# A change to a kernel

A Trainium2 kernel in Tile for eight cores. Each change is traced through the code before it is run; then its result is given, and at the end why.

## The inputs

From the reference program:

~~~python
kernel_name = 'mk_conv_preact_d2_conv_nhwc512_r4_dd1042'
_drawn_inputs = setup_float32
def setup_float32(seed: int=0):
    np.random.seed(seed)
    _w = jnp.asarray
    def _rec_inputs():
        import jax
        import jax.numpy as jnp
        _gk = jax.random.key(0)
        x = -0.0002091 + 1 * jax.random.normal(jax.random.fold_in(_gk, 1), (16, 28, 28, 128), jnp.float32)
        return x
    x = _rec_inputs()
    def _L0_conv_setup():
        import jax, jax.numpy as jnp
        import numpy as np
        from jax import lax
        NUM_GROUPS = 32
        key = jax.random.key(0)
        kx, kw = jax.random.split(key)
        B, H, Wd, Cin = (16, 28, 28, 128)
        filters = 128
        x = jax.random.normal(kx, (B, H, Wd, Cin), dtype=jnp.float32)
        W = jax.random.normal(kw, (3, 3, Cin // NUM_GROUPS, filters), dtype=jnp.float32) * 0.05
        return {'x': x, 'W': W}
    _L0_conv_all = _L0_conv_setup()
    _L0_conv_in = {k: v for k, v in _L0_conv_all.items() if k in ('W',)}
    del _L0_conv_all
    def _L1_conv_setup():
        import jax, jax.numpy as jnp
        import numpy as np
        DIM = 128
        HEADS = 16
        HEAD_DIM = DIM // HEADS
        K = 7
        R = (K - 1) // 2
        SCALE = HEAD_DIM ** (-0.5)
        key = jax.random.key(0)
        k0, k1, k2, k3 = jax.random.split(key, 4)
        x = jax.random.normal(k0, (8, 56, 56, DIM), jnp.float32)
        w_qkv = jax.random.normal(k1, (DIM, 3 * DIM), jnp.float32) * 0.02
        b_qkv = jnp.zeros((3 * DIM,), jnp.float32)
        rpb = jax.random.normal(k2, (HEADS, 2 * K - 1, 2 * K - 1), jnp.float32) * 0.02
        w_proj = jax.random.normal(k3, (DIM, DIM), jnp.float32) * 0.02
        b_proj = jnp.zeros((DIM,), jnp.float32)
        return {'x': x, 'w_qkv': w_qkv, 'b_qkv': b_qkv, 'rpb': rpb, 'w_proj': w_proj, 'b_proj': b_proj}
    _L1_conv_all = _L1_conv_setup()
    _L1_conv_in = {k: v for k, v in _L1_conv_all.items() if k in ('w_qkv', 'b_qkv', 'rpb', 'w_proj', 'b_proj')}
    del _L1_conv_all
    return {'x': x, 'L0_conv_W': _L0_conv_in['W'], 'L1_conv_w_qkv': _L1_conv_in['w_qkv'], 'L1_conv_b_qkv': _L1_conv_in['b_qkv'], 'L1_conv_rpb': _L1_conv_in['rpb'], 'L1_conv_w_proj': _L1_conv_in['w_proj'], 'L1_conv_b_proj': _L1_conv_in['b_proj']}
def setup_float32(seed=0):
    import zlib
    import numpy as np
    out = dict(_drawn_inputs(seed))
    spreads = {'L1_conv_b_qkv': (0.0, 0.416), 'L1_conv_b_proj': (0.0, 0.1)}
    factors = {'L1_conv_w_qkv': 8.0, 'L1_conv_rpb': 8.0, 'L1_conv_w_proj': 2.697}
    for name, (base, spread) in spreads.items():
        noise = np.random.default_rng([zlib.crc32(name.encode()), seed]).standard_normal(out[name].shape)
        drawn = base * np.exp(spread * noise) if base else spread * noise
        out[name] = jnp.asarray(drawn.astype(out[name].dtype))
    for name, factor in factors.items():
        out[name] = (out[name] * factor).astype(out[name].dtype)
    return out
def setup_inputs():
    return {k: jnp.asarray(v).astype(jnp.bfloat16) for k, v in setup_float32(0).items()}
~~~

## The kernel

This version passes the check below. Lines that stand in the diff are not repeated here, as marked.

~~~python
import numpy as np
import ml_dtypes
import concourse.bass as bass
import concourse.tile as tile
from concourse import mybir
from concourse.libnrt import (
    TRN2_NUM_CORES_PER_NODE,
    PhysicalAddress,
    get_dma_mask_from_physical,
    logical_to_physical_core_id,
)
BF = mybir.dt.bfloat16
F32 = mybir.dt.float32
ACT = mybir.ActivationFunctionType
OP = mybir.AluOpType
SCALE = 8.0 ** -0.5
IOFF = 44
IW = 188
NK = 121
BANDS = [(0, 8, 0, 0), (8, 4, 5, 1), (12, 4, 9, 1), (16, 4, 13, 1), (20, 8, 17, 2)]
NQ = [8, 4, 8]
SLOTS = [
    [(0, 0)],
    [(0, 1), (0, 2)],
    [(0, 4)],
    [(0, 3), (1, 0)],
    [(1, 1), (1, 2), (1, 3), (2, 1)],
    [(1, 4), (2, 0)],
    [(2, 2), (2, 3), (3, 1), (3, 2)],
    [(2, 4), (3, 0)],
    [(3, 4), (4, 1)],
    [(4, 0)],
    [(4, 2), (4, 3)],
    [(4, 4)],
    [(3, 3)],
]
BLOCKS = [(0, 8), (8, 13)]
PIECES = [(0, 448), (448, 336)]
def input_shard_spec():
    return {"x": (("core_a", "core_b", "hbm"), None, None, None)}
def _start(t, q):
    return max(0, q - 3) if t == 0 else (q if t == 1 else min(q, 4))
def _shift(t, q):
    return 6 - q if t == 0 else 3 - q
def _consts():
    c = np.zeros((128, 0), np.float32)
    where = {}
    def put(name, a):
        nonlocal c
        full = np.zeros((128, a.shape[1]), np.float32)
        full[: a.shape[0]] = a
        where[name] = (c.shape[1], a.shape[1])
        c = np.concatenate([c, full], axis=1)
# ... lines 54 to 68 stand in the diff
    for t in range(3):
        for q in range(NQ[t]):
            s = _start(t, q)
            cm[:, off] = (kc >= s) & (kc < s + 7)
            off += 1
    put("cm", cm)
    for lo in range(7):
        base = 0 if lo < 3 else (2 if lo < 5 else 4)
        m = np.zeros((99, IW))
        for r in range(99):
            dh = r // 11 + base
# ... lines 80 to 92 stand in the diff
        for d in range(8):
            sel[r, s, 32 * g + 8 * j + d] = 1
    put("sel", sel.reshape(128, 1024))
    return c.astype(ml_dtypes.bfloat16), where
def kernel(tc, ins, outs):
    nc = tc.nc
    x, W = ins["x"], ins["L0_conv_W"]
    wqkv, bqkv = ins["L1_conv_w_qkv"], ins["L1_conv_b_qkv"]
    rpb, wproj, bproj = ins["L1_conv_rpb"], ins["L1_conv_w_proj"], ins["L1_conv_b_proj"]
    out = outs[0]
    carr, where = _consts()
    cdram = nc.inline_tensor(carr, name="ctab")
    gdram = nc.inline_tensor(
        (np.equal.outer(np.arange(128) // 4, np.arange(128) // 4) * 0.25).astype(np.float32), name="gtab"
    )
# ... lines 108 to 198 stand in the diff
            q = nr * nq
            ps = psS.tile([128, 2, 512], F32, name="es", tag="S")
            for r in range(nr):
                dsh = _shift(rt, r)
                lo = _start(rt, r) + dsh
                k = 0 if lo < 3 else (1 if lo < 5 else 2)
                s = IOFF + 11 * (dsh - 2 * k)
                l = C(f"i{lo}", 99)[:, s : s + 121]
                for hh in range(2):
                    o = ps[0:NK, hh, 0 : 8 * q].rearrange("p (h q) -> p h q", q=q)[:, :, r * nq : r * nq + nq]
                    c0 = coff[t] + hh * 8 * nq
                    nc.tensor.matmul(o, l, tT[k][0:99, c0 : c0 + 8 * nq], start=True, stop=True)
            e = cp.tile([128, 16, q], BF, name=f"E{rt}{t}")
            nc.scalar.copy(e[0:NK].rearrange("p (a h) q -> p a (h q)", a=2), ps[0:NK, :, 0 : 8 * q])
            ET[rt, t] = e
        def gn(src, outs_, eps):
            st = wp.tile([128, 2, 6], F32, name="st")
            for h in range(2):
# ... lines 217 to 227 stand in the diff
            nc.vector.tensor_tensor(sq[:], gs[:, 0:1], gs[:, 0:1], OP.mult)
            ve = wp.tile([128, 1], F32, name="ve")
            nc.vector.scalar_tensor_tensor(ve[:], gs[:, 1:2], eps, sq[:], OP.add, OP.subtract)
            rs = wp.tile([128, 1], F32, name="rs")
            nc.gpsimd.tensor_tensor(rs[:], ve[:], mhalf[:], OP.pow)
            for dst, ln in outs_:
                nc.vector.tensor_scalar(dst, ln, gs[:, 0:1], rs[:], OP.subtract, OP.mult)
        xT, x1, xn2, kT, qb, at, xs = [], [], [], [], [], [], []
        for i in range(2):
            xT.append(cp.tile([128, 784], BF, name=f"xT{i}"))
            x1.append(cp.tile([128, 784], BF, name=f"x1{i}"))
            xn2.append(cp.tile([128, 28, 28], BF, name=f"xn2{i}"))
            kT.append(cp.tile([128, 5, 308], BF, name=f"kT{i}"))
            xs.append(cp.tile([128, 5, 28, 11], BF, name=f"xs{i}"))
            qb.append(cp.tile([128, 8, 28, 28], BF, name=f"qb{i}"))
            at.append(cp.tile([128, 28, 28], BF, name=f"at{i}"))
        def pre1(i):
            pt = psW.tile([128, 7, 112], BF, name="xtp", tag="w")
            for k in range(7):
# ... lines 247 to 280 stand in the diff
                nc.tensor.matmul(pq[:], wq[:, 0:128], xn2[i][:, sl, :], start=True, stop=True)
                nc.scalar.activation(
                    qT[:, 392 * h : 392 * h + 392],
                    pq[:].rearrange("c a b -> c (a b)"),
                    ACT.Identity,
                    bias=bqf[:, 0:1],
                    scale=SCALE,
                )
            for h in range(8):
# ... lines 290 to 298 stand in the diff
                    r, c = tiles[a + u]
                    kr, kc = BANDS[r][2], BANDS[c][2]
                    nc.tensor.matmul(
                        pv[0:NK, u, :],
                        xs[i][:, c].rearrange("c a b -> c (a b)")[:, 11 * kr : 11 * kr + NK],
                        wq[:, 256:384],
                        start=True,
                        stop=True,
                    )
                dst = bass.AP(
                    vm[i].tensor if hasattr(vm[i], "tensor") else vm[i][:].tensor,
                    vm[i][0:NK, a].offset,
                    [vm[i][0:NK].ap[0], [128, 4 * n], [40, 4], [1, 8]],
                )
                src = pv[0:NK, 0:n, :].rearrange("p t (g j d) -> p (t g) j d", j=4, d=8)
                nc.scalar.copy(dst, src)
        brow = cp.tile([1, 128], BF, name="brow")
        def make_brow():
# ... lines 317 to 393 stand in the diff
            nc.vector.tensor_copy(Rb[:], R[:])
            nq = 64 * (ns - 1) + (16 if ns < 8 else 64)
            Os = wp.tile([128, 512], BF, name="Os")
            nc.scalar.copy(Os[:, 0:nq], O[:, 0:nq])
            pr = psW.tile([128, 512], F32, name="pr", tag="w")
            for s in range(ns):
                nc.tensor.matmul(
                    pr[:, 64 * s : 64 * s + 64],
                    C("sel")[:, 128 * s : 128 * s + 128],
                    Rb[:],
                    start=True,
# ... lines 405 to 422 stand in the diff
            po = psW.tile([112, 4, 128], F32, name="po", tag="w")
            a2 = at[i][:].rearrange("c a b -> c (a b)")[:, t0 : t0 + n].rearrange("c (p k) -> c p k", k=k)
            x2 = x1[i][:, t0 : t0 + n].rearrange("c (p k) -> c p k", k=k)
            for u in range(k):
                nc.tensor.matmul(po[:, u, :], a2[:, :, u], wpj[:], start=True, stop=False)
                nc.tensor.matmul(po[:, u, :], x2[:, :, u], C("ident"), start=False, stop=False)
# ... lines 429 to 462 stand in the diff
                        sem = cc.sems[2 * i + b]
                        ov = out.rearrange("(r i) h w c -> i r (h w) c", i=2)[i][:, t0 : t0 + n, :].rearrange(
                            "r (p k) c -> p r (k c)", k=k
                        )
                        if rank:
                            dst_phys = logical_to_physical_core_id(
                                arm.logical - rank, arm.node_id_4, trn_type="TRN2"
                            )
                            pa = PhysicalAddress.from_phys(dst_phys)
                            mask = get_dma_mask_from_physical(arm.pa.phys, dst_phys)
                            cc.remote_dma(
                                land[:, rank, cs],
                                res[:, cs],
                                remote_sem=sem,
                                pid=pa.pnc,
                                routing_id=pa.rid,
                                dma_engine_mask=mask,
                            )
                        else:
                            inc = 0
                            for r in range(1, 8):
# ... lines 484 to 490 stand in the diff
~~~

## The check

Each version is built for the chip and then run in the instruction-level simulator with its race detector on. The run must end, and the outputs must be finite and agree with the reference within bounds. A version can fail by a data race, a semaphore race, a deadlock, NaN or inf, wrong values, a read of memory that it has not written, or a refusal by the build. The simulator fills memory that was never written with NaN and refuses most reads of bytes that still belong to an earlier tile. Tile gives a tile its slot at its first write; tiles of one tag take their slots in the order in which the code first writes them, while other ready work may be reordered; a deadlock over slots is found when the kernel is built.

## Change 1, to the kernel above

~~~diff
--- before.py
+++ after.py
@@ -54,15 +54,16 @@
     p = np.arange(128)
     put("ident", np.eye(128))
     put("blk", (p[:, None] // 4 == p[None, :] // 4).astype(np.float32))
+    put("rep", (np.arange(4)[:, None] == p[None, :] % 4).astype(np.float32))
     put("qm", ((p[:, None] // 8) % 8 == np.arange(8)[None, :]).astype(np.float32))
     put("one", np.ones((128, 128)))
-    z = np.zeros((128, 63))
-    z[:, 31] = 1
-    put("z", z)
-    zr = np.zeros((128, 4, 32))
-    for j in range(4):
-        zr[:, j, 16 + j :: 4] = 1
-    put("zr", zr.reshape(128, 128))
+    ts = np.zeros((117, 11, 99))
+    for sh in range(-4, 7):
+        for m in range(99):
+            b = m % 11 + sh
+            if 0 <= b < 13:
+                ts[m // 11 * 13 + b, sh + 4, m] = 1
+    put("ts", ts.reshape(117, 1089))
     cm = np.zeros((99, 20))
     kc = np.arange(99) % 11
     off = 0
@@ -80,13 +81,13 @@
             if lo <= dh <= lo + 6:
                 m[r, r + IOFF] = 1
         put(f"i{lo}", m)
-    ts = np.zeros((117, 11, 99))
-    for sh in range(-4, 7):
-        for m in range(99):
-            b = m % 11 + sh
-            if 0 <= b < 13:
-                ts[m // 11 * 13 + b, sh + 4, m] = 1
-    put("ts", ts.reshape(117, 1089))
+    z = np.zeros((128, 63))
+    z[:, 31] = 1
+    put("z", z)
+    zr = np.zeros((128, 4, 32))
+    for j in range(4):
+        zr[:, j, 16 + j :: 4] = 1
+    put("zr", zr.reshape(128, 128))
     sel = np.zeros((128, 8, 128))
     for r in range(128):
         g, s, j = r // 32, (r % 32) // 4, r % 4
@@ -108,91 +109,103 @@
     with (
         tc.tile_pool(name="const", bufs=1) as cp,
         tc.tile_pool(name="work", bufs=2) as wp,
-        tc.tile_pool(name="pp", bufs=3) as pp,
+        tc.tile_pool(name="pp", bufs=5) as pp,
         tc.tile_pool(name="psS", bufs=2, space=bass.MemoryType.PSUM) as psS,
         tc.tile_pool(name="psO", bufs=1, space=bass.MemoryType.PSUM) as psO,
         tc.tile_pool(name="psW", bufs=2, space=bass.MemoryType.PSUM) as psW,
     ):
         land = cp.tile([112, 8, 14 * 128], BF, name="land")
         res = cp.tile([112, 14 * 128], BF, name="res")
-        xt = []
-        for i in range(2):
-            t = cp.tile([112, 7, 128], BF, name=f"xt{i}")
-            nc.sync.dma_start(out=t[:], in_=x[i].rearrange("h w c -> (h w) c").rearrange("(p k) c -> p k c", k=7))
-            xt.append(t)
         nconst = carr.shape[1]
         ct = cp.tile([128, nconst], BF, name="ct")
         def C(name, rows=128):
             o, n = where[name]
             return ct[0:rows, o : o + n]
-        split = where["i0"][0]
-        nc.scalar.dma_start(out=ct[:, 0:split], in_=cdram[:, 0:split])
+        e1, e2 = where["ts"][0], where["i0"][0]
+        xt = []
+        for i in range(2):
+            xt.append(cp.tile([112, 7, 128], BF, name=f"xt{i}"))
         rp = cp.tile([16, 169], BF, name="rp")
-        nc.scalar.dma_start(out=rp[:], in_=rpb.rearrange("n a b -> n (a b)"))
         gm = cp.tile([128, 128], F32, name="gm")
-        nc.scalar.dma_start(out=gm[:], in_=gdram[:, :])
-        wc = cp.tile([128, 9, 128], BF, name="wc")
-        wsrc = W.rearrange("a b i o -> i (a b) o")
-        for g in range(32):
-            eng = nc.gpsimd if g % 2 else nc.sync
-            eng.dma_start(out=wc[4 * g : 4 * g + 4], in_=wsrc)
-        nc.scalar.dma_start(out=ct[:, split:], in_=cdram[:, split:])
+        w4 = cp.tile([4, 9, 128], BF, name="w4")
         wq = cp.tile([128, 384], BF, name="wq")
+        wpj = cp.tile([128, 128], BF, name="wpj")
+        bq = cp.tile([128, 3], BF, name="bq")
+        bp = cp.tile([1, 128], BF, name="bp")
+        def ldx(i):
+            nc.sync.dma_start(
+                out=xt[i][:], in_=x[i].rearrange("h w c -> (h w) c").rearrange("(p k) c -> p k c", k=7)
+            )
+        ldx(0)
+        nc.scalar.dma_start(out=ct[:, 0:e1], in_=cdram[:, 0:e1])
+        nc.gpsimd.dma_start(out=rp[:], in_=rpb.rearrange("n a b -> n (a b)"))
+        nc.scalar.dma_start(out=w4[:], in_=W.rearrange("a b i o -> i (a b) o"))
+        nc.sync.dma_start(out=gm[:], in_=gdram[:, :])
+        nc.sync.dma_start(out=ct[:, e1:e2], in_=cdram[:, e1:e2])
+        nc.scalar.dma_start(out=ct[:, e2:], in_=cdram[:, e2:])
+        ldx(1)
         nc.sync.dma_start(out=wq[:], in_=wqkv[:, :])
-        wpj = cp.tile([128, 128], BF, name="wpj")
+        nc.sync.dma_start(out=bq[:], in_=bqkv.rearrange("(a p) -> p a", p=128))
         nc.sync.dma_start(out=wpj[:], in_=wproj[:, :])
-        bq = cp.tile([128, 3], BF, name="bq")
-        nc.gpsimd.dma_start(out=bq[:], in_=bqkv.rearrange("(a p) -> p a", p=128))
-        bp = cp.tile([1, 128], BF, name="bp")
         nc.sync.dma_start(out=bp[:], in_=bproj.rearrange("(a p) -> a p", a=1))
-        vm = []
+        xnp, vm = [], []
         for i in range(2):
-            t = cp.tile([128, 25, 4, 4, 32], BF, name=f"vm{i}")
-            nc.gpsimd.memset(t[:].rearrange("p t g j c -> p (t g j c)").bitcast(mybir.dt.uint32), 0)
-            vm.append(t)
-        xnp = []
+            xnp.append(cp.tile([128, 30, 30], BF, name=f"xnp{i}"))
+            vm.append(cp.tile([128, 25, 4, 4, 32], BF, name=f"vm{i}"))
+        mhalf = cp.tile([128, 1], F32, name="mhalf")
+        nc.gpsimd.memset(mhalf[:], -0.5)
         for i in range(2):
-            t = cp.tile([128, 30, 30], BF, name=f"xnp{i}")
-            nc.gpsimd.memset(t[:].rearrange("p a b -> p (a b)").bitcast(mybir.dt.uint32), 0)
-            xnp.append(t)
-        mhalf = cp.tile([128, 1], F32, name="mhalf")
-        nc.vector.memset(mhalf[:], -0.5)
+            nc.gpsimd.memset(xnp[i][:].rearrange("p a b -> p (a b)").bitcast(mybir.dt.uint32), 0)
+        def zero_vm(i):
+            for r in range(5):
+                nc.gpsimd.memset(
+                    vm[i][:, 5 * r : 5 * r + 5].rearrange("p t g j c -> p (t g j c)").bitcast(mybir.dt.uint32), 0
+                )
         wd = cp.tile([128, 9, 128], BF, name="wd")
-        nc.vector.tensor_tensor(wd[:], wc[:], C("blk").unsqueeze(1).broadcast_to([128, 9, 128]), OP.mult)
+        def make_wd():
+            for a in range(3):
+                pw = psW.tile([128, 3, 128], F32, name="pw", tag="w")
+                nc.tensor.matmul(
+                    pw[:], C("rep", 4), w4[:, 3 * a : 3 * a + 3, :], start=True, stop=True
+                )
+                nc.vector.tensor_tensor(
+                    wd[:, 3 * a : 3 * a + 3, :], pw[:], C("blk").unsqueeze(1).broadcast_to([128, 3, 128]), OP.mult
+                )
         bqf = cp.tile([128, 3], F32, name="bqf")
-        nc.vector.tensor_scalar(bqf[:, 0:1], bq[:, 0:1], SCALE, None, OP.mult)
-        nc.vector.tensor_copy(bqf[:, 1:3], bq[:, 1:3])
-        rT = []
-        for k, b in enumerate((0, 2, 4)):
-            pt = psW.tile([128, 16], BF, name="rtp", tag="w")
-            nc.tensor.transpose(pt[0:117, :], rp[:, 13 * b : 13 * b + 117], C("ident", 16)[:, 0:16])
-            t = cp.tile([128, 16], BF, name=f"rT{k}")
-            nc.vector.tensor_copy(t[0:117, :], pt[0:117, :])
-            rT.append(t)
+        def make_bq():
+            nc.vector.tensor_scalar(bqf[:, 0:1], bq[:, 0:1], SCALE, None, OP.mult)
+            nc.vector.tensor_copy(bqf[:, 1:3], bq[:, 1:3])
+        rT, tT = [], []
         coff = [0, 8 * 16, 12 * 16]
         qoff = [0, 8, 12]
-        tT = []
-        for k in range(3):
-            pt = psW.tile([128, 320], F32, name="ttp", tag="w")
-            for t in range(3):
-                nq = NQ[t]
-                for q in range(nq):
-                    s = 99 * (4 + _shift(t, q))
-                    o = pt[0:99, coff[t] : coff[t] + 16 * nq].rearrange("p (n q) -> p n q", q=nq)[:, :, q]
-                    nc.tensor.matmul(o, C("ts", 117)[:, s : s + 99], rT[k][0:117, :], start=True, stop=True)
-            e = wp.tile([128, 320], BF, name="tte")
-            nc.scalar.activation(e[0:99, :], pt[0:99, :], ACT.Exp)
-            tt = cp.tile([128, 320], BF, name=f"tT{k}")
-            for t in range(3):
-                nq = NQ[t]
-                sl = slice(coff[t], coff[t] + 16 * nq)
-                nc.vector.tensor_tensor(
-                    tt[0:99, sl].rearrange("p (n q) -> p n q", q=nq),
-                    e[0:99, sl].rearrange("p (n q) -> p n q", q=nq),
-                    C("cm", 99)[:, qoff[t] : qoff[t] + nq].unsqueeze(1).broadcast_to([99, 16, nq]),
-                    OP.mult,
-                )
-            tT.append(tt)
+        def make_T():
+            for k, b in enumerate((0, 2, 4)):
+                pt = psW.tile([128, 16], BF, name="rtp", tag="w")
+                nc.tensor.transpose(pt[0:117, :], rp[:, 13 * b : 13 * b + 117], C("ident", 16)[:, 0:16])
+                t = cp.tile([128, 16], BF, name=f"rT{k}")
+                nc.vector.tensor_copy(t[0:117, :], pt[0:117, :])
+                rT.append(t)
+            for k in range(3):
+                pt = psW.tile([128, 320], F32, name="ttp", tag="w")
+                for t in range(3):
+                    nq = NQ[t]
+                    for q in range(nq):
+                        s = 99 * (4 + _shift(t, q))
+                        o = pt[0:99, coff[t] : coff[t] + 16 * nq].rearrange("p (n q) -> p n q", q=nq)[:, :, q]
+                        nc.tensor.matmul(o, C("ts", 117)[:, s : s + 99], rT[k][0:117, :], start=True, stop=True)
+                e = wp.tile([128, 320], BF, name="tte")
+                nc.scalar.activation(e[0:99, :], pt[0:99, :], ACT.Exp)
+                tt = cp.tile([128, 320], BF, name=f"tT{k}")
+                for t in range(3):
+                    nq = NQ[t]
+                    sl = slice(coff[t], coff[t] + 16 * nq)
+                    nc.vector.tensor_tensor(
+                        tt[0:99, sl].rearrange("p (n q) -> p n q", q=nq),
+                        e[0:99, sl].rearrange("p (n q) -> p n q", q=nq),
+                        C("cm", 99)[:, qoff[t] : qoff[t] + nq].unsqueeze(1).broadcast_to([99, 16, nq]),
+                        OP.mult,
+                    )
+                tT.append(tt)
         ET = {}
         def build_E(rt, t):
             nr, nq = NQ[rt], NQ[t]
@@ -217,11 +230,9 @@
                 nc.vector.bn_stats(st[:, h, :], src[:, 392 * h : 392 * h + 392])
             mv = wp.tile([128, 2], F32, name="mv")
             nc.vector.bn_aggr(mv[:], st[:].rearrange("p a b -> p (a b)"))
-            m2 = wp.tile([128, 2], F32, name="m2")
-            nc.vector.tensor_copy(m2[:, 0:1], mv[:, 0:1])
-            nc.vector.scalar_tensor_tensor(m2[:, 1:2], mv[:, 0:1], mv[:, 0:1], mv[:, 1:2], OP.mult, OP.add)
+            nc.vector.scalar_tensor_tensor(mv[:, 1:2], mv[:, 0:1], mv[:, 0:1], mv[:, 1:2], OP.mult, OP.add)
             pg = psW.tile([128, 2], F32, name="pg", tag="w")
-            nc.tensor.matmul(pg[:], gm[:], m2[:], start=True, stop=True)
+            nc.tensor.matmul(pg[:], gm[:], mv[:], start=True, stop=True)
             gs = wp.tile([128, 2], F32, name="gs")
             nc.vector.tensor_copy(gs[:], pg[:])
             sq = wp.tile([128, 1], F32, name="sq")
@@ -247,34 +258,40 @@
                 nc.tensor.transpose(pt[:, k, :], xt[i][:, k, :], C("ident", 112)[:, 0:112])
             nc.scalar.copy(xT[i][:].rearrange("c (p k) -> c k p", k=7), pt[:])
             gn(xT[i][:], [(xnp[i][:, 1:29, 1:29], xT[i][:].rearrange("c (h w) -> c h w", w=28))], 1e-5)
-        def conv(i):
-            for h in range(2):
-                pc = psW.tile([128, 14, 28], F32, name="pc", tag="w")
-                for t in range(9):
-                    kh, kw = divmod(t, 3)
-                    nc.tensor.matmul(
-                        pc[:],
-                        wd[:, t, :],
-                        xnp[i][:, 14 * h + kh : 14 * h + kh + 14, kw : kw + 28],
-                        start=(t == 0),
-                        stop=(t == 8),
-                    )
-                sl = slice(392 * h, 392 * h + 392)
-                nc.vector.tensor_tensor(x1[i][:, sl], pc[:].rearrange("c a b -> c (a b)"), xT[i][:, sl], OP.add)
+        def conv(i, h):
+            pc = psW.tile([128, 14, 28], F32, name="pc", tag="w")
+            for t in range(9):
+                kh, kw = divmod(t, 3)
+                nc.tensor.matmul(
+                    pc[:],
+                    wd[:, t, :],
+                    xnp[i][:, 14 * h + kh : 14 * h + kh + 14, kw : kw + 28],
+                    start=(t == 0),
+                    stop=(t == 8),
+                )
+            sl = slice(392 * h, 392 * h + 392)
+            nc.vector.tensor_tensor(x1[i][:, sl], pc[:].rearrange("c a b -> c (a b)"), xT[i][:, sl], OP.add)
+        def pre2(i):
             v = x1[i][:].rearrange("c (h w) -> c h w", w=28)
             gn(
                 x1[i][:],
                 [(xn2[i][:], v)] + [(xs[i][:, c], v[:, :, BANDS[c][2] : BANDS[c][2] + 11]) for c in range(5)],
                 1e-5,
             )
-        def qkv(i):
+        def kproj(i):
+            kf = wp.tile([128, 28, 28], BF, name="kf")
+            for h in range(2):
+                sl = slice(14 * h, 14 * h + 14)
+                pk = psW.tile([128, 14, 28], F32, name="pk", tag="w")
+                nc.tensor.matmul(pk[:], wq[:, 128:256], xn2[i][:, sl, :], start=True, stop=True)
+                nc.scalar.activation(kf[:, sl, :], pk[:], ACT.Identity, bias=bqf[:, 1:2])
+            for c in range(5):
+                k0 = BANDS[c][2]
+                nc.vector.tensor_copy(
+                    kT[i][:, c].rearrange("c (a b) -> c a b", b=11), kf[:, :, k0 : k0 + 11]
+                )
+        def qproj(i):
             qT = wp.tile([128, 784], BF, name="qT")
-            for c in range(5):
-                pk = psW.tile([128, 308], F32, name="pk", tag="w")
-                nc.tensor.matmul(
-                    pk[:], wq[:, 128:256], xs[i][:, c].rearrange("c a b -> c (a b)"), start=True, stop=True
-                )
-                nc.scalar.activation(kT[i][:, c], pk[:], ACT.Identity, bias=bqf[:, 1:2])
             for h in range(2):
                 sl = slice(14 * h, 14 * h + 14)
                 pq = psW.tile([128, 14, 28], F32, name="pq", tag="w")
@@ -290,9 +307,9 @@
                 nc.vector.tensor_scalar(
                     qb[i][:, h].rearrange("c a b -> c (a b)"), qT[:], C("qm")[:, h : h + 1], None, OP.mult
                 )
-        def vproj(i):
+        def vproj(i, groups=range(7)):
             tiles = [(r, c) for r in range(5) for c in range(5)]
-            for a in range(0, 25, 4):
+            for a in [4 * g for g in groups]:
                 n = min(4, 25 - a)
                 pv = psW.tile([128, 4, 128], F32, name="pv", tag="w")
                 for u in range(n):
@@ -317,77 +334,100 @@
             pb = psW.tile([1, 128], F32, name="pb", tag="w")
             nc.tensor.matmul(pb[:], bq[:, 2:3], wpj[:], start=True, stop=True)
             nc.vector.tensor_tensor(brow[:], pb[:], bp[:], OP.add)
-        def attend(i, b):
+        live = {}
+        def tiles_of(si):
+            off, res_ = 0, []
+            for r, c in SLOTS[si]:
+                q = BANDS[r][1] * BANDS[c][1]
+                res_.append((r, c, off, q))
+                off += q
+            return res_, off
+        def scores(i, si):
+            S = psS.tile([128, 2, 512], F32, name="S", tag="S")
+            P = pp.tile([128, 2, 512], BF, name="P")
+            info, width = tiles_of(si)
+            for r, c, off, q in info:
+                q0, nr, kr, _ = BANDS[r]
+                c0, ncl, _, _ = BANDS[c]
+                for hh in range(2):
+                    pr = slice(64 * hh, 64 * hh + 64)
+                    o = (
+                        S[0:NK, hh, :]
+                        .rearrange("p (h q) -> p h q", q=64)[:, :, off : off + q]
+                        .rearrange("p h (a b) -> p h a b", b=ncl)
+                    )
+                    nc.tensor.matmul(
+                        o,
+                        kT[i][pr, c, 11 * kr : 11 * kr + NK],
+                        qb[i][pr, :, q0 : q0 + nr, c0 : c0 + ncl],
+                        start=True,
+                        stop=True,
+                        tile_position=(64 * hh, 0),
+                    )
+            S3 = S[0:NK].rearrange("p a (h q) -> p (a h) q", q=64)[:, :, 0:width]
+            P3 = P[0:NK].rearrange("p a (h q) -> p (a h) q", q=64)
+            nc.scalar.activation(P3[:, :, 0:width], S3, ACT.Exp)
+            live[i, si] = P3
+            runs = []
+            for r, c, off, q in info:
+                ty = (BANDS[r][3], BANDS[c][3])
+                if runs and runs[-1][0] == ty:
+                    runs[-1][3] += 1
+                else:
+                    runs.append([ty, off, q, 1])
+            for ty, off, q, n in runs:
+                for eng, h0, h1 in ((nc.gpsimd, 0, 6), (nc.vector, 6, 16)):
+                    pv_ = P3[:, h0:h1, off : off + n * q].rearrange("p h (t q) -> p h t q", q=q)
+                    ev = ET[ty][0:NK, h0:h1].unsqueeze(2).broadcast_to([NK, h1 - h0, n, q])
+                    eng.tensor_tensor(pv_, pv_, ev, OP.mult)
+        def mix(i, si):
+            b = 0 if si < BLOCKS[0][1] else 1
             s0, s1 = BLOCKS[b]
             ns = s1 - s0
-            O = psO.tile([128, 512], F32, name="O", tag="O")
-            D = psO.tile([128, 64], F32, name="D", tag="D")
-            for si in range(s0, s1):
-                sl = SLOTS[si]
-                S = psS.tile([128, 2, 512], F32, name="S", tag="S")
-                P = pp.tile([128, 2, 512], BF, name="P")
-                info = []
-                off = 0
-                for r, c in sl:
-                    q0, nr, kr, rt = BANDS[r]
-                    c0, ncl, kc, cl = BANDS[c]
-                    q = nr * ncl
-                    info.append((r, c, off, q))
-                    for hh in range(2):
-                        pr = slice(64 * hh, 64 * hh + 64)
-                        o = (
-                            S[0:NK, hh, :]
-                            .rearrange("p (h q) -> p h q", q=64)[:, :, off : off + q]
-                            .rearrange("p h (a b) -> p h a b", b=ncl)
-                        )
-                        nc.tensor.matmul(
-                            o,
-                            kT[i][pr, c, 11 * kr : 11 * kr + NK],
-                            qb[i][pr, :, q0 : q0 + nr, c0 : c0 + ncl],
-                            start=True,
-                            stop=True,
-                            tile_position=(64 * hh, 0),
-                        )
-                    off += q
-                S3 = S[0:NK].rearrange("p a (h q) -> p (a h) q", q=64)[:, :, 0:off]
-                P3 = P[0:NK].rearrange("p a (h q) -> p (a h) q", q=64)
-                nc.scalar.activation(P3[:, :, 0:off], S3, ACT.Exp)
-                for r, c, o_, q in info:
-                    e = ET[BANDS[r][3], BANDS[c][3]]
-                    eng = nc.gpsimd if si % 3 == 2 else nc.vector
-                    eng.tensor_tensor(P3[:, :, o_ : o_ + q], P3[:, :, o_ : o_ + q], e[0:NK], OP.mult)
-                for r, c, o_, q in info:
-                    t = 5 * r + c
-                    for j in range(4):
-                        for g in range(4):
-                            n = 4 * g + j
-                            nc.tensor.matmul(
-                                O[32 * g : 32 * g + 32, 64 * (si - s0) + o_ : 64 * (si - s0) + o_ + q],
-                                vm[i][0:NK, t, g, j, :],
-                                P3[:, n, o_ : o_ + q],
-                                start=(j == 0),
-                                stop=(j == 3),
-                                tile_position=(0, 32 * g),
-                            )
-                last = si == s1 - 1
+            if si == s0:
+                live["O"] = psO.tile([128, 512], F32, name="O", tag="O")
+                live["D"] = psO.tile([128, 64], F32, name="D", tag="D")
+            O, D = live["O"], live["D"]
+            P3 = live[i, si]
+            info, width = tiles_of(si)
+            for r, c, o_, q in info:
+                t = 5 * r + c
                 for j in range(4):
                     for g in range(4):
                         n = 4 * g + j
-                        m = 4 * (si - s0) + j
-                        if ns < 8 and last:
-                            l = C("zr", NK)[:, 32 * j : 32 * j + 32]
-                            rhs = P3[:, n, 0:16].unsqueeze(1).broadcast_to([NK, 4, 16])
-                        else:
-                            l = C("z", NK)[:, 31 - m : 63 - m]
-                            rhs = P3[:, n, 0:64]
                         nc.tensor.matmul(
-                            D[32 * g : 32 * g + 32, :],
-                            l,
-                            rhs,
-                            start=(si == s0 and j == 0),
-                            stop=(last and j == 3),
+                            O[32 * g : 32 * g + 32, 64 * (si - s0) + o_ : 64 * (si - s0) + o_ + q],
+                            vm[i][0:NK, t, g, j, :],
+                            P3[:, n, o_ : o_ + q],
+                            start=(j == 0),
+                            stop=(j == 3),
                             tile_position=(0, 32 * g),
                         )
+            last = si == s1 - 1
+            for j in range(4):
+                for g in range(4):
+                    n = 4 * g + j
+                    m = 4 * (si - s0) + j
+                    if ns < 8 and last:
+                        l = C("zr", NK)[:, 32 * j : 32 * j + 32]
+                        rhs = P3[:, n, 0:16].unsqueeze(1).broadcast_to([NK, 4, 16])
+                    else:
+                        l = C("z", NK)[:, 31 - m : 63 - m]
+                        rhs = P3[:, n, 0:64]
+                    nc.tensor.matmul(
+                        D[32 * g : 32 * g + 32, :],
+                        l,
+                        rhs,
+                        start=(si == s0 and j == 0),
+                        stop=(last and j == 3),
+                        tile_position=(0, 32 * g),
+                    )
+            if last:
+                normalize(i, b)
+        def normalize(i, b):
+            s0, s1 = BLOCKS[b]
+            ns = s1 - s0
+            O, D = live["O"], live["D"]
             R = wp.tile([128, 64], F32, name="R")
             nc.vector.reciprocal(R[:], D[:])
             Rb = wp.tile([128, 64], BF, name="Rb")
@@ -405,18 +445,16 @@
                     stop=True,
                 )
             for si in range(s0, s1):
-                off = 64 * (si - s0)
-                for r, c in SLOTS[si]:
-                    q0, nr, kr, rt = BANDS[r]
-                    c0, ncl, kc, cl = BANDS[c]
-                    q = nr * ncl
+                for r, c, o_, q in tiles_of(si)[0]:
+                    off = 64 * (si - s0) + o_
+                    q0, nr, _, _ = BANDS[r]
+                    c0, ncl, _, _ = BANDS[c]
                     nc.vector.tensor_tensor(
                         at[i][:, q0 : q0 + nr, c0 : c0 + ncl],
                         Os[:, off : off + q].rearrange("p (a b) -> p a b", b=ncl),
                         pr[:, off : off + q].rearrange("p (a b) -> p a b", b=ncl),
                         OP.mult,
                     )
-                    off += q
         def project(i, b):
             t0, n = PIECES[b]
             k = n // 112
@@ -429,34 +467,42 @@
                 nc.tensor.matmul(po[:, u, :], C("one", 1)[:, 0:112], brow[:], start=False, stop=True)
             c0 = 128 * (7 * i + 4 * b)
             nc.scalar.copy(res[:, c0 : c0 + 128 * k], po[:, 0:k, :].rearrange("p k c -> p (k c)"))
+        zero_vm(0)
         pre1(0)
+        make_wd()
+        conv(0, 0)
+        conv(0, 1)
+        make_T()
+        make_bq()
         make_brow()
-        conv(0)
+        pre2(0)
         for t in range(3):
             build_E(0, t)
-        qkv(0)
-        vproj(0)
+        kproj(0)
+        qproj(0)
+        vproj(0, range(0, 2))
         for t in range(3):
             build_E(1, t)
-        for t in range(3):
-            build_E(2, t)
-        pre1(1)
-        conv(1)
-        attend(0, 0)
-        qkv(1)
-        vproj(1)
-        project(0, 0)
-        attend(0, 1)
-        project(0, 1)
-        attend(1, 0)
-        project(1, 0)
-        attend(1, 1)
-        project(1, 1)
+        zero_vm(1)
+        todo = [
+            lambda: vproj(0, range(2, 4)),
+            lambda: vproj(0, range(4, 7)),
+            lambda: [build_E(2, t) for t in range(3)],
+            lambda: pre1(1),
+            lambda: conv(1, 0),
+            lambda: conv(1, 1),
+            lambda: pre2(1),
+            lambda: kproj(1),
+            lambda: qproj(1),
+            lambda: vproj(1, range(0, 2)),
+            lambda: vproj(1, range(2, 4)),
+            lambda: vproj(1, range(4, 7)),
+        ]
         with tc.collective(replica_groups=[list(range(8))], shared_outs=[land[:]], sems=4) as cc:
-            for arm in tc.SwitchCoreId([mybir.EngineType.Pool, mybir.EngineType.SP], n=TRN2_NUM_CORES_PER_NODE):
-                rank = arm.logical % 8
-                for i in range(2):
-                    for b in range(2):
+            def ship(pieces):
+                for arm in tc.SwitchCoreId([mybir.EngineType.Pool, mybir.EngineType.SP], n=TRN2_NUM_CORES_PER_NODE):
+                    rank = arm.logical % 8
+                    for i, b in pieces:
                         t0, n = PIECES[b]
                         k = n // 112
                         cs = slice(128 * (7 * i + 4 * b), 128 * (7 * i + 4 * b + k))
@@ -484,7 +530,22 @@
                                 sp = logical_to_physical_core_id(arm.logical + r, arm.node_id_4, trn_type="TRN2")
                                 inc += bin(get_dma_mask_from_physical(sp, arm.pa.phys)).count("1")
                             nc.sync.dma_start(out=ov[:, 0:1], in_=res[:, cs].unsqueeze(1))
-                            if i == 0 and b == 0:
+                            if (i, b) == (0, 0):
                                 cc.wait_entry_barrier(synchronizes=[land[:]])
                             cc.wait_inc(sem, inc, acquire=[land[:, :, cs]])
                             nc.sync.dma_start(out=ov[:, 1:8], in_=land[:, 1:8, cs])
+            seq = [(i, si) for i in range(2) for si in range(13)]
+            LAG = 2
+            for k in range(len(seq) + LAG):
+                if k < len(seq):
+                    scores(*seq[k])
+                if k >= LAG:
+                    i, si = seq[k - LAG]
+                    mix(i, si)
+                    if si == 7 or si == 12:
+                        project(i, si == 12)
+                if todo:
+                    todo.pop(0)()
+                if k == 19:
+                    ship([(0, 0), (0, 1)])
+            ship([(1, 0), (1, 1)])
~~~

### Trace

1. Hunks in order.
- `_consts`: adds `rep` (4x128), moves `ts` before `cm`, moves `z`, `zr` after the `i{lo}` tables; column offsets in `ct` change.
- Setup: `pp` bufs 3 to 5; `wc` replaced by `w4` [4,9,128]; `ct` loaded in three DMAs split at `e1`, `e2`; `zero_vm`, `make_wd` (new PSUM tile `pw`, tag "w"), `make_bq`, `make_T` become functions; `mhalf` memset moves to GpSimd.
- `gn`: `m2` dropped, `mv[:, 1:2]` updated in place.
- `conv(i, h)`, `pre2`, `kproj` (new `kf`, `pk` [128,14,28]), `qproj`.
- `vproj` takes `groups`.
- `attend` split into `scores`, `mix`, `normalize`; E multiply merged into runs, split over GpSimd and Vector.
- `normalize`: `off` from `tiles_of`.
- Call order: a `todo` list.
- `ship(pieces)` inside `tc.collective`, with the attention loop, `LAG = 2`, also inside it.

2. Constants. `ct[:, 0:e1]`, `ct[:, e1:e2]`, `ct[:, e2:]` cover every column. Order: ident, blk, rep, qm, one | ts, cm | i0..i6, z, zr, sel. All reads go through `C(name)` and `where`, so the offsets follow. Closed.

3. `make_wd`. `matmul(pw[:], C("rep", 4), w4[:, 3a:3a+3, :])`: K=4 from partition 0, M=128, N=384 fp32 = 1536 bytes, inside one 2 KiB bank. Output row p is w4[p % 4], the content of the old `wc` row p. One term with weight 1 is exact. The `tensor_tensor` has one PSUM input (`pw`) and `blk` from SBUF, on Vector. a=0..2 fill all nine taps before `conv(0, 0)`.

4. `gn`. `mv[:, 1:2] = mean*mean + var`, output identical to the second input element, column 0 untouched; `mv` equals the old `m2`. `kproj`: `kf` is written in two halves of 392 columns; copies take `kf[:, :, k0:k0+11]`, k0 = 0, 5, 9, 13, 17, last end 28. The layout (28 rows, 11 columns) equals the old `xs` layout. `make_bq` precedes `kproj(0)`. Sound.

5. Is every `ET[ty]` built before `scores` looks it up? `build_E(2, t)` is `todo` item 2, popped at the end of k=2. Row type 2 needs r=4. Slots 0..2 use rows 0 only; slot 3 uses rows 0, 1; the first r=4 is (4,1) in slot 8. Closed by order.

6. Is `vm` written before `mix` reads it? `mix(0, si)` runs at k=si+2, after `todo` items 0..k-1. Groups 0,1 (t=0..7) come first; item 0 (k=0) gives t=8..15; item 1 (k=1) gives t=16..24. `mix(0, 0)` at k=2 follows all. Image 1: `qproj(1)` popped at k=8, `vproj(1, range(4, 7))` at k=11; `scores(1, 0)` at k=13, `mix(1, 0)` at k=15. `zero_vm(i)` covers t=0..24 in five memsets and precedes the first `vproj(i)`. Each memset is 5*512 bf16 = 5120 bytes at a multiple of 4.

7. Runs. Slot 4: (1,1),(1,2),(1,3),(2,1), all type (1,1), q=16: one run n=4, columns 0..64. Slot 3: (0,3) type (0,1), (1,0) type (1,0): two runs of q=32. Slot 10: (4,2),(4,3) type (2,1), n=2, q=32. Slot 12: n=1, q=16, width 16. `ev` is [121, h, n, q] with step 0 on n, three free dims. GpSimd takes heads 0..5, Vector 6..15, both on SBUF `P` and `ET`, disjoint bytes, all starting at partition 0. Each GpSimd run reads only partitions its own core handles and columns that Scalar wrote.

8. Unwritten `P`? Slots 0..11 have width 64, so `P3[:, n, 0:64]` is written. Slot 12 is `last` with ns=5 and reads `P3[:, n, 0:16]` only. Closed by `if ns < 8 and last`.

9. Slots. `P`: tiles k-2, k-1, k live at trip k, three of five. `S` (two slots, shared with `es`) is released by the Exp or the Scalar copy, each depending only on earlier lines. `O`, `D` have one slot each: block 1's `O` is first written at `mix(0, 8)` (k=10); block 0's readers in `normalize` were written at k=9 and need only `mix(0, 0..7)` and `work` slots for `R` and `Os`. Every "w" tile is consumed within the function that makes it. `live["O"]` is read in `normalize` before being replaced. No cycle appears. PSUM: psS 2x2 banks, O 1, D 1, psW 2x1 = 8, unchanged.

10. Accumulation groups across the interleave. `D`'s group stays open over eight trips while `S` and "w" matmuls with `start=True` run. The Trainium skill, "PSUM — Partial Sum Buffer", states that a first matmul clears bits only in its own bank and quadrants. Those tiles occupy other banks. In `O` each four-matmul group per quadrant closes before the next start there, and the skill's "TensorE: Matmul & The Clock Gate" states matmuls complete in program order.

11. SBUF. `pp` grows 2x2 KiB, `kf` adds 2x1568 bytes; `w4` reserves what `wc` did. Totals per partition, in bytes: land 28672, res 3584, xt 3584, ct about 2x4100 = 8200, w4+wd 4608, vm 51200, xnp 3600, qb 25088, kT+xs 12320, xT/x1/xn2/at 12544, ET 2x16x400 = 12800, tT 1920, wq/wpj/gm 1536, work about 10000, pp 10240: about 190000, some 20 KiB under 208 KiB.

12. `project(i, si == 12)`: `PIECES[True]` is `PIECES[1]`, `4 * True` = 4. Piece 0 covers pixels 0..447, rows 0..15; slots 0..7 hold every tile of rows bands 0, 1, 2 ((2,0)..(2,4) in slots 4..7). Closed.

13. `ship`. `project(0, 0)` at k=9, `project(0, 1)` at k=14, `ship([(0, 0), (0, 1)])` at k=19; `project(1, *)` at k=22 and k=27, before the second `ship`. Semaphores 0..3, one per piece, each with one `cc.wait_inc(sem, inc, ...)`. `cc.wait_entry_barrier` still comes with (0,0), the first piece. Does rank 0 waiting at k=19 block its own compute in a cycle? The senders' own `res` for image 0 depends on no other core, so the wait likely delays but resolves. Remote writes of image 1 go to `land` columns 896..1792, disjoint from image 0's being read. No DMA transposes exist in the printed code. How the builder treats compute inside `tc.collective` and two `SwitchCoreId` blocks, the Trainium skill does not say.

14. Weighing. No printed line shows a fault. The riskiest new access is rank 0's read of `land[:, 1:8, cs]` in mid-loop, closed by `cc.wait_inc(sem, inc, acquire=[land[:, :, cs]])` on a per-piece semaphore. The remaining risk is a build refusal or deadlock from the compute and tile allocation now inside the collective block. The forecast is a pass.

Verdict before the run: it passes the check (chance of passing: 60 in 100).

### Result

The version passed the check.

## Why change 1 passed

A near version read memory that it had not written, or went out of bounds:

~~~text
concourse.bass_interp.WorkerFailure: Worker process crashed during simulation: 1 (exit code 1), 2 (exit code 1), 3 (exit code 1), 4 (exit code 1), 5 (exit code 1), 6 (exit code 1), 7 (exit code 1), 8 (exit code 1)
Worker 1 raised RuntimeError: Attempt to read data for sbuf tensor brow_160 (id: 39) accessed memory that's uninitialized
(The other workers' errors are in this exception's `raised`, and on stderr.)
~~~

From that version to this one:

~~~diff
--- before.py
+++ after.py
@@ -475,4 +475,5 @@
         make_T()
         make_bq()
+        make_brow()
         pre2(0)
         for t in range(3):
@@ -497,5 +498,4 @@
             lambda: vproj(1, range(2, 4)),
             lambda: vproj(1, range(4, 7)),
-            make_brow,
         ]
         with tc.collective(replica_groups=[list(range(8))], shared_outs=[land[:]], sems=4) as cc:
~~~

The attention loop now pops one `todo` item per trip, so each helper must be written in the code before its first reader. `brow` is a const tile with a single writer, `nc.vector.tensor_tensor(brow[:], pb[:], bp[:], OP.add)` in `make_brow`. Its reader is the last matmul of each group in `project`, `matmul(po[:, u, :], C("one", 1)[:, 0:112], brow[:], start=False, stop=True)`. This version calls `make_brow()` directly after `make_bq()`, before the loop, so that read has a write to wait on.

In the near version `make_brow` was the thirteenth `todo` item, index 12, popped at the end of trip k=12. With `LAG = 2`, `mix(0, 7)` and `project(0, False)` run at k=9, three trips earlier. Tile draws its dependencies from the order in which accesses are written in the code, so a read written before any write of `brow` waits on nothing. The message names exactly this tensor, `brow_160`, as read uninitialized by worker 1; all eight workers crashed, and every core runs `project`, but the other seven errors are not printed.

The rule comes from the code order and the check's refusal of unwritten reads: a deferred writer must be popped before the trip of its first reader. The other deferred items meet it: `build_E(2, t)` at k=2 before slot 8, the last `vproj(1, ...)` at k=11 before `mix(1, 0)` at k=15.

The trace in hindsight. The forecast was right through steps 5, 6 and 13, which checked writer-before-reader order for `ET`, `vm` and `res`, but no step checked `brow`, the access the near version broke. Step 11 holds as an estimate: "ct about 2x4100 = 8200" rounds 1024+1089+63+128+20+8+4x128 = 2844 columns plus seven 188-column tables (1316), which give 4160 columns, 8320 bytes; the total still fits. Step 13's "rank 0 waiting at k=19" is loose: here `cc.wait_inc` itself holds no engine; the later read of `land` waits. Its doubt about compute inside `tc.collective` and two `SwitchCoreId` blocks rested on builder behaviour; the pass settles that it builds and simulates, not chip behaviour.

To carry over. When setup helpers are deferred into a list popped once per loop trip, find for every tile they write, small bias rows included, the trip of its first reader and confirm the pop comes earlier in code order.
